# A change to a kernel

A Trainium2 kernel in raw Bass. Each change is traced through the code before it is run; then its result is given, and at the end why.

## The inputs

From the reference program:

~~~python
kernel_name = 'mk_seq_postln_d1_jaxref_r4_ce4fcf'
_drawn_inputs = setup_inputs
def setup_inputs(seed: int=0):
    np.random.seed(seed)
    _w = jnp.asarray
    def _L0_attn_setup():
        import jax, jax.numpy as jnp
        import numpy as np
        B, N, D = (2, 512, 256)
        H, FD, HD = (16, 16, 64)
        ENC = 128
        EPS = 1e-12
        RD = 4.0
        RRD = 2.0
        R2 = float(np.sqrt(2.0))
        def taylor_exp(x):
            x2 = (x[..., :, None] * x[..., None, :]).reshape(*x.shape[:-1], FD * FD) / R2
            return jnp.concatenate([jnp.ones_like(x[..., :1]), x / RRD, x2 / RD], axis=-1)
        key = jax.random.key(seed)
        ks = jax.random.split(key, 7)
        s = 1.0 / np.sqrt(D)
        x = jax.random.normal(ks[0], (B, N, D), dtype=jnp.float32)
        Wq = jax.random.normal(ks[1], (H * FD, D), dtype=jnp.float32) * s
        Wk = jax.random.normal(ks[2], (H * FD, D), dtype=jnp.float32) * s
        Wv = jax.random.normal(ks[3], (H * HD, D), dtype=jnp.float32) * s
        Wk_enc = jax.random.normal(ks[4], (H * FD, D), dtype=jnp.float32) * s
        Wv_enc = jax.random.normal(ks[5], (H * HD, D), dtype=jnp.float32) * s
        Wout = jax.random.normal(ks[6], (D, H * HD), dtype=jnp.float32) * s
        return {'x': x, 'Wq': Wq, 'Wk': Wk, 'Wv': Wv, 'Wk_enc': Wk_enc, 'Wv_enc': Wv_enc, 'Wout': Wout}
    _L0_attn_in = _L0_attn_setup()
    def _L0_ffn_setup():
        import jax, jax.numpy as jnp
        import numpy as np
        E, H, I = (8, 256, 1024)
        B, S = (4, 512)
        key = jax.random.key(seed)
        k0, k1, k2, k3 = jax.random.split(key, 4)
        s = 0.02
        return {'hidden_states': jax.random.normal(k0, (B, S, H), dtype=jnp.float32), 'w1': jax.random.normal(k1, (E, H, I), dtype=jnp.float32) * s, 'b1': jnp.zeros((E, I), dtype=jnp.float32), 'w2': jax.random.normal(k2, (E, I, H), dtype=jnp.float32) * s, 'b2': jnp.zeros((E, H), dtype=jnp.float32), 'wr': jax.random.normal(k3, (H, E), dtype=jnp.float32) * s, 'br': jnp.zeros((E,), dtype=jnp.float32)}
    _L0_ffn_in = _L0_ffn_setup()
    _d = {'L0_attn_x': _L0_attn_in['x'], 'L0_attn_Wq': _L0_attn_in['Wq'], 'L0_attn_Wk': _L0_attn_in['Wk'], 'L0_attn_Wv': _L0_attn_in['Wv'], 'L0_attn_Wk_enc': _L0_attn_in['Wk_enc'], 'L0_attn_Wv_enc': _L0_attn_in['Wv_enc'], 'L0_attn_Wout': _L0_attn_in['Wout'], 'L0_ffn_w1': _L0_ffn_in['w1'], 'L0_ffn_b1': _L0_ffn_in['b1'], 'L0_ffn_w2': _L0_ffn_in['w2'], 'L0_ffn_b2': _L0_ffn_in['b2'], 'L0_ffn_wr': _L0_ffn_in['wr'], 'L0_ffn_br': _L0_ffn_in['br']}
    _x0 = _d['L0_attn_x']
    _d['L0_attn_x'] = jax.random.normal(jax.random.fold_in(jax.random.key(seed), 1), (8, 512, 256), dtype=_x0.dtype)
    del _x0
    return _d
def setup_inputs(seed=0):
    import zlib
    import numpy as np
    out = dict(_drawn_inputs(seed))
    spreads = {'L0_ffn_b1': (0.0, 0.409), 'L0_ffn_b2': (0.0, 0.1), 'L0_ffn_br': (0.0, 0.1)}
    factors = {}
    for name, (base, spread) in spreads.items():
        noise = np.random.default_rng([zlib.crc32(name.encode()), seed]).standard_normal(out[name].shape)
        drawn = base * np.exp(spread * noise) if base else spread * noise
        out[name] = jnp.asarray(drawn.astype(out[name].dtype))
    for name, factor in factors.items():
        out[name] = (out[name] * factor).astype(out[name].dtype)
    return out
~~~

## The kernel

This version passes the check below. Parts that the changes do not touch are left out, as marked.

~~~python
from contextlib import ExitStack
import numpy as np
import concourse.bass as bass
from concourse import mybir
F32 = mybir.dt.float32
F32R = mybir.dt.float32r
BF16 = mybir.dt.bfloat16
I32 = mybir.dt.int32
ALU = mybir.AluOpType
ACT = mybir.ActivationFunctionType
AX = mybir.AxisListType
P = 128
B, N, D = 8, 512, 256
H, FD, HD = 16, 16, 64
NT = N // P
KD = D // P
PAIRS = H // 2
PM = 4
NK = N + P
E, I = 8, 1024
TOK = B * N
TT = TOK // P
IC = I // P
SLOTS = TT + E - 1
CQ = float(1.0 / (4.0 * np.sqrt(2.0)))
HALF_ROOT = float(np.sqrt(0.5))
EPS_Z, EPS_LN = 1e-12, 1e-5
SKIP = 2 * TOK
BLOCKS = [(NT, 0, 0), (0, 0, 512), (1, 128, 1024), (3, 384, 1408), (2, 256, 1536)]
HALVES = [(0, 1024), (1024, 1792)]
ONES = 32
RING = 2
USES = 42
U_Q, U_K, U_KE, U_V, U_YT, U_LG, U_HEAD = 0, 1, 2, 3, 8, 9, 10
def attention_and_experts(nc, xT_in, x_in, wqk_in, wv_in, wo_in, w1_in, b1_in, w2_in, b2_in, wr_in, br_in, out):
    ybuf = nc.dram_tensor("attention_rows", [TOK + 1, D], F32).ap()
    with ExitStack() as ctx:
        def sem(name):
            return ctx.enter_context(nc.semaphore(name))
        logits = ctx.enter_context(nc.sbuf_tensor("logits", [P, TT, E], F32))
        ident = ctx.enter_context(nc.sbuf_tensor("ident", [P, P], F32))
        attention(nc, sem, xT_in, x_in, wqk_in, wv_in, wo_in, wr_in, br_in, ybuf, logits, ident)
        experts(nc, sem, w1_in, b1_in, w2_in, b2_in, ybuf, logits, ident, out)
def attention(nc, sem, xT_in, x_in, wqk_in, wv_in, wo_in, wr_in, br_in, ybuf, logits, ident):
    with ExitStack() as ctx:
        def sb(name, shape, dt=F32):
            return ctx.enter_context(nc.sbuf_tensor(name, shape, dt))
        def ps(name, shape):
            return ctx.enter_context(nc.psum_tensor(name, shape, F32))
        wqk_h, wqk_l = sb("wqk_h", [P, 3, KD, D], F32R), sb("wqk_l", [P, 3, KD, D], F32R)
        wv_h, wv_l = sb("wv_h", [P, 2, KD, I], F32R), sb("wv_l", [P, 2, KD, I], F32R)
        wo = sb("wo", [P, PAIRS, D])
        wr = sb("wr", [P, KD, E])
        br = sb("br", [P, E])
# ... lines 55 to 59 left out
        kop = sb("kop", [P, RING, NK], F32R)
        raw = sb("raw", [P, 2, 1024])
        weights_h, weights_l = sb("weights_h", [P, 2, 1792], F32R), sb("weights_l", [P, 2, 1792], F32R)
        values_h = sb("values_h", [P, NT + 1, H, HD + ONES], F32R)
        values_l = sb("values_l", [P, NT + 1, H, HD], F32R)
        att = sb("att", [P, 2, N])
        denoms = sb("denoms", [P, 2, N])
        y = sb("y", [P, NT, D])
        xrow = raw[:, 1, :].rearrange("p (t d) -> p t d", t=NT)
        yT = raw[:, 0, :].rearrange("p (t n) -> p t n", n=P)
        stats = sb("stats", [P, NT, 6])
        mv = sb("mv", [P, NT, 2])
        sdev = sb("sdev", [P, NT])
        rstd = sb("rstd", [P, NT])
        one, minus_one = sb("one", [P, 1]), sb("minus_one", [P, 1])
        part_i = sb("part_i", [P, 1], I32)
        odd_i = sb("odd_i", [P, 1], I32)
        cq = sb("cq", [P, 2])
        zrow = sb("zrow", [1, D])
        slot = [ps("slot0", [P, 1024]), ps("slot1", [P, 1024])]
        osum = [ps("osum0", [P, N]), ps("osum1", [P, N])]
        ysum = ps("ysum", [P, NT * D])
        w_loaded = [sem("w_loaded0"), sem("w_loaded1")]
        small_loaded = sem("small_loaded")
        w_split = sem("w_split")
        consts = sem("consts")
        zeroed = sem("zeroed")
        masks = sem("masks")
        cq_ready = sem("cq_ready")
        xT_loaded, xrow_loaded = sem("xT_loaded"), sem("xrow_loaded")
        x_split = sem("x_split")
        slot_full = sem("slot_full")
        slot_free = [sem("slot_free0"), sem("slot_free1")]
        qk_hi, qk_lo = sem("qk_hi"), sem("qk_lo")
        op_ready = [sem(f"op_ready{i}") for i in range(RING)]
        v_hi = sem("v_hi")
        squared, masked, parts = sem("squared"), sem("masked"), sem("parts")
        o_full, copied, divided, att_used = sem("o_full"), sem("copied"), sem("divided"), sem("att_used")
        inverted = sem("inverted")
        y_step, sd_ready, y_ready = sem("y_step"), sem("sd_ready"), sem("y_ready")
        yT_ready = sem("yT_ready")
        y_stored = sem("y_stored")
        pool_passed, dve_passed = sem("pool_passed"), sem("dve_passed")
        CHUNKS = [(0, 0), (0, 1), (0, 2), (1, 0), (1, 1), (1, 2), (1, 3)]
        STEPS = 2 + 2 * NT
        FREED = U_HEAD // 2
        def use(it, u):
            if isinstance(it, int) and it == 0:
                return u if u < U_YT else u - 2
            if isinstance(it, int) and it == B:
                return B * USES - 2 + (u - U_YT)
            return it * USES + (u - 2)
        def batches(eng, body):
            body(0, True, False)
            with eng.Fori(1, B - 1) as it:
                body(it, False, False)
            body(B - 1, False, True)
        block = ctx.enter_context(nc.Block())
        @block.sync
        def _(sp):
            sp.dma_start(xT[:, :, :], xT_in[0]).then_inc(xT_loaded, 16)
            for n, (kind, c) in enumerate(CHUNKS):
                if n >= 2:
                    sp.wait_ge(w_split, 2 * (n - 1))
                src = wqk_in[:, c, :] if kind == 0 else wv_in[:, c, :]
                sp.dma_start(raw[:, n % 2, 0:src.shape[1]], src).then_inc(w_loaded[n % 2], 16)
            sp.dma_start(wo[:, :, :], wo_in).then_inc(small_loaded, 16)
            sp.dma_start(wr[:, :, :], wr_in).then_inc(small_loaded, 16)
            sp.dma_start(br[:, :], br_in.partition_broadcast(P)).then_inc(small_loaded, 16)
            sp.wait_ge(zeroed, 1)
            sp.dma_start(ybuf[0:1, :], zrow[:, :]).then_inc(small_loaded, 16)
            def body(it, first, last):
                sp.wait_ge(qk_hi, it * 4 + 4)
                sp.wait_ge(qk_lo, it * 4 + 4)
                for p in range(PAIRS):
                    m, r = p // PM, 32 * (p % PM)
                    if p >= RING:
                        sp.wait_ge(slot_full, use(it, U_HEAD + 4 * (p - RING) + 4))
                    elif not first:
                        sp.wait_ge(slot_full, use(it, U_HEAD + 4 * (p - RING + PAIRS) + 4) - USES)
                    for c in range(4):
                        sp.dma_start(kop[32 * c:32 * c + 32, p % RING, :].bitcast(F32),
                                     (kh, kl, kh, kl)[c][r:r + 32, m, :].bitcast(F32)).then_inc(op_ready[p % RING], 16)
                        sp.dma_start(qop[32 * c:32 * c + 32, p % RING, :, :].bitcast(F32),
                                     (qh, ql, ql, qh)[c][r:r + 32, m, :, :].bitcast(F32)).then_inc(op_ready[p % RING], 16)
                    if p == RING - 1:
                        if not last:
                            sp.wait_ge(x_split, it * 2 + 2)
                            sp.dma_start(xT[:, :, :], xT_in[it + 1]).then_inc(xT_loaded, 16)
                        if not first:
                            store(it - 1)
                sp.wait_ge(parts, it * (4 * H) + 4 * H)
                sp.dma_start(xrow[:, :, :], x_in[it]).then_inc(xrow_loaded, 16)
            def store(it):
                sp.wait_ge(y_ready, it * NT + NT)
                sp.dma_start(ybuf[1:TOK + 1, :].rearrange("(b t p) d -> b p t d", p=P, t=NT)[it],
                             y[:, :, :]).then_inc(y_stored, 16)
            batches(sp, body)
            store(B - 1)
            sp.wait_ge(y_stored, 16 * B)
            sp.wait_ge(small_loaded, 64)
        @block.gpsimd
        def _(pool):
            pool.memset(zrow[:, :], 0.0).then_inc(zeroed, 1)
            pool.iota(part_i[:, :], [[0, 1]], base=0, channel_multiplier=1).then_inc(consts, 1)
            pool.memset(ident[:, :], 0.0).then_inc(masks, 1)
            pool.memset(one[:, :], 1.0).then_inc(masks, 1)
            pool.memset(minus_one[:, :], -1.0).then_inc(masks, 1)
            pool.wait_ge(masks, 3)
            pool.tensor_copy(values_h[:, :, :, HD:HD + ONES].rearrange("p t h o -> p (t h) o"),
                             one[:, :].unsqueeze(2).to_broadcast([P, (NT + 1) * H, ONES])).then_inc(consts, 1)
            pool.affine_select(out=ident[:, :], in_=ident[:, :], compare_op=ALU.not_equal, fill=1.0, base=0,
                               pattern=[[-1, P]], channel_multiplier=1).then_inc(consts, 1)
            def split_x(b):
                pool.wait_ge(xT_loaded, b * 16 + 16)
                pool.sem_inc(pool_passed, 1)
                if not (isinstance(b, int) and b == 0):
                    pool.wait_ge(slot_full, use(b, U_V + NT + 1) - USES if not (isinstance(b, int) and b == 1)
                                 else use(0, U_V + NT) + 1)
                    pool.sem_inc(pool_passed, 1)
                pool.tensor_copy(xh[:, :, :], xT[:, :, :]).then_inc(x_split, 1)
                pool.wait_ge(x_split, b * 2 + 1)
                pool.tensor_tensor(xl[:, :, :], xT[:, :, :], xh[:, :, :].bitcast(F32), ALU.subtract).then_inc(x_split, 1)
            split_x(0)
            def body(it, first, last):
                def cut(k, a, blocks):
                    w = raw[:, k, a:a + blocks * P].rearrange("p (b c) -> p b c", b=blocks)
                    pool.affine_select(out=w, in_=w, compare_op=ALU.is_ge, fill=-0.5, base=0,
                                       pattern=[[0, blocks], [1, P]], channel_multiplier=-1).then_inc(masked, 1)
                def divide(p):
                    pool.wait_ge(copied, it * (3 * H) + (6 * p + 6))
                    pool.sem_inc(pool_passed, 1)
                    pool.tensor_tensor(denoms[:, p % 2, :], denoms[:, p % 2, :], minus_one[:, :].to_broadcast([P, N]),
                                       ALU.pow).then_inc(inverted, 1)
                    pool.wait_ge(inverted, it * PAIRS + (p + 1))
                    pool.tensor_tensor(att[:, p % 2, :], att[:, p % 2, :], denoms[:, p % 2, :],
                                       ALU.mult).then_inc(divided, 1)
                for h in range(H):
                    pool.wait_ge(squared, it * (2 * H) + (2 * h + 1))
                    pool.sem_inc(pool_passed, 1)
                    cut(0, 512, 1)
                    pool.wait_ge(squared, it * (2 * H) + (2 * h + 2))
                    pool.sem_inc(pool_passed, 1)
                    cut(1, 0, 1)
                    cut(1, 384, 2)
                    if h >= 2 and h % 2 == 0:
                        divide(h // 2 - 1)
                    if h == 8 and not last:
                        split_x(it + 1)
                divide(PAIRS - 1)
            batches(pool, body)
        @block.scalar
        def _(act):
            def body(it, first, last):
                def square(h):
                    for half, (a, b) in enumerate(HALVES):
                        u = U_HEAD + 2 * h + half
                        act.wait_ge(slot_full, use(it, u) + 1)
                        if h >= 1 or not first:
                            act.wait_ge(parts, it * (4 * H) + (4 * h - 2 + 2 * half))
                        act.activation(raw[:, half, 0:b - a], slot[half][:, 0:b - a], ACT.Square,
                                       bias=HALF_ROOT).then_inc(squared, 1)
                def copy_sums(h):
                    p, r = h // 2, HD * (h % 2)
                    act.wait_ge(o_full, it * H + (h + 1))
                    if p >= 2 or not first:
                        act.wait_ge(att_used, it * PAIRS + (p - 1))
                    act.activation(att[r:r + HD, p % 2, :], osum[h % 2][0:HD, :], ACT.Copy).then_inc(copied, 1)
                    for o in range(0, HD, ONES):
                        act.activation(denoms[r + o:r + o + ONES, p % 2, :], osum[h % 2][HD:HD + ONES, :],
                                       ACT.Identity, bias=EPS_Z).then_inc(copied, 1)
                act.wait_ge(slot_full, use(it, U_Q) + 1)
                if first:
                    act.wait_ge(cq_ready, 4)
                for s in range(2):
                    act.activation(qh[:, :, s, :], slot[0][:, :].rearrange("p (m n) -> p m n", m=2), ACT.Copy,
                                   scale=cq[:, s:s + 1]).then_inc(qk_hi, 1)
                act.wait_ge(slot_full, use(it, U_K) + 1)
                act.activation(kh[:, :, 0:N], slot[1][:, :].rearrange("p (m n) -> p m n", m=2),
                               ACT.Copy).then_inc(qk_hi, 1)
                act.wait_ge(slot_full, use(it, U_KE) + 1)
                act.activation(kh[:, :, N:NK], slot[0][:, 0:2 * P].rearrange("p (m n) -> p m n", m=2),
                               ACT.Copy).then_inc(qk_hi, 1)
                for t in range(NT + 1):
                    act.wait_ge(slot_full, use(it, U_V + t) + 1)
                    if t == 0 and not first:
                        act.wait_ge(o_full, it * H)
                    act.activation(values_h[:, t, :, 0:HD],
                                   slot[(U_V + t) % 2][:, :].rearrange("p (h d) -> p h d", h=H),
                                   ACT.Copy).then_inc(v_hi, 1)
                    if t == 2 and not first:
                        deviation(it - 1)
                for h in range(H):
                    square(h)
                    if h >= 1:
                        copy_sums(h - 1)
                copy_sums(H - 1)
            def deviation(b):
                act.wait_ge(y_step, b * STEPS + (STEPS - 1))
                act.activation(sdev[:, :], mv[:, :, 1], ACT.Sqrt, bias=EPS_LN).then_inc(sd_ready, 1)
            batches(act, body)
            deviation(B - 1)
        @block.vector
        def _(dve):
            dve.wait_ge(consts, 1)
            dve.tensor_scalar(odd_i[:, :], part_i[:, :], 4, 1, ALU.logical_shift_right,
# ... lines 266 to 268 left out
            dve.wait_ge(cq_ready, 2)
            dve.tensor_scalar(cq[:, 1:2], cq[:, 0:1], CQ, None, ALU.mult).then_inc(cq_ready, 1)
            dve.wait_ge(cq_ready, 3)
            dve.tensor_scalar(cq[:, 0:1], cq[:, 1:2], -1.0, CQ, ALU.mult, ALU.add).then_inc(cq_ready, 1)
            for n, (kind, c) in enumerate(CHUNKS):
                hi, lo = (wqk_h, wqk_l) if kind == 0 else (wv_h, wv_l)
                if kind == 0:
                    hi, lo = hi[:, c, :, :].rearrange("p k n -> p (k n)"), lo[:, c, :, :].rearrange("p k n -> p (k n)")
                else:
                    hi, lo = hi[:, c // 2, c % 2, :], lo[:, c // 2, c % 2, :]
                src = raw[:, n % 2, 0:hi.shape[1]]
                dve.wait_ge(w_loaded[n % 2], 16 * (n // 2 + 1))
                dve.tensor_copy(hi, src).then_inc(w_split, 1)
                dve.wait_ge(w_split, 2 * n + 1)
                dve.tensor_tensor(lo, src, hi.bitcast(F32), ALU.subtract).then_inc(w_split, 1)
            dve.wait_ge(cq_ready, 4)
            def body(it, first, last):
                def low(dst, src, factor, hi, ready, free):
                    dve.wait_ge(qk_hi, it * 4 + max(ready, 2))
                    op = dve.scalar_tensor_tensor(dst, src, factor, hi.bitcast(F32), ALU.mult, ALU.subtract)
                    op.then_inc(qk_lo, 1)
                    if free is not None:
                        dve.wait_ge(qk_lo, it * 4 + ready)
                        dve.sem_inc(slot_free[free], 1)
                def low_values(t):
                    dve.wait_ge(v_hi, it * (NT + 1) + (t + 1))
                    u = U_V + t
                    dve.tensor_tensor(values_l[:, t, :, :], slot[u % 2][:, :].rearrange("p (h d) -> p h d", h=H),
                                      values_h[:, t, :, 0:HD].bitcast(F32), ALU.subtract).then_inc(slot_free[u % 2], 1)
                def split_weights(h):
                    for k, (a, b) in enumerate(HALVES):
                        dve.wait_ge(masked, it * (3 * H) + (3 * h + 1 + 2 * k))
                        if (h >= 2 or not first) and k == 0:
                            dve.wait_ge(o_full, it * H + (h - 1))
                        src = raw[:, k, 0:b - a]
                        dve.tensor_scalar(weights_h[:, h % 2, a:b], src, 0.5, None, ALU.add).then_inc(parts, 1)
                        dve.wait_ge(parts, it * (4 * H) + (4 * h + 2 * k + 1))
                        dve.scalar_tensor_tensor(weights_l[:, h % 2, a:b], src, 0.5,
                                                 weights_h[:, h % 2, a:b].bitcast(F32), ALU.add,
                                                 ALU.subtract).then_inc(parts, 1)
                m2 = "p (m n) -> p m n"
                for s in range(2):
                    low(ql[:, :, s, :], slot[0][:, :].rearrange(m2, m=2), cq[:, s:s + 1], qh[:, :, s, :],
                        1 + s, 0 if s else None)
                low(kl[:, :, 0:N], slot[1][:, :].rearrange(m2, m=2), 1.0, kh[:, :, 0:N], 3, 1)
                low(kl[:, :, N:NK], slot[0][:, 0:2 * P].rearrange(m2, m=2), 1.0, kh[:, :, N:NK], 4, 0)
                low_values(0)
                low_values(1)
                if not first:
                    moments(it - 1)
                low_values(2)
                if not first:
                    normalise(it - 1)
                low_values(3)
                low_values(4)
                if not first:
                    logits_of(it, it - 1)
                for h in range(H):
                    split_weights(h)
            def moments(b):
                dve.wait_ge(att_used, b * PAIRS + PAIRS)
                dve.wait_ge(xrow_loaded, b * 16 + 16)
                if not (isinstance(b, int) and b == 0):
                    dve.wait_ge(y_stored, b * 16)
                dve.tensor_tensor(y[:, :, :], ysum[:, :].rearrange("p (t d) -> p t d", t=NT), xrow[:, :, :],
                                  ALU.add).then_inc(y_step, 1)
                dve.wait_ge(y_step, b * STEPS + 1)
                for t in range(NT):
                    dve.bn_stats(stats[:, t, :], y[:, t, :]).then_inc(y_step, 1)
                dve.wait_ge(y_step, b * STEPS + (1 + NT))
                dve.sem_inc(dve_passed, 1)
                for t in range(NT):
                    dve.bn_aggr(mv[:, t, :], stats[:, t, :]).then_inc(y_step, 1)
            def normalise(b):
                dve.wait_ge(sd_ready, b + 1)
                dve.reciprocal(rstd[:, :], sdev[:, :]).then_inc(y_step, 1)
                dve.wait_ge(y_step, b * STEPS + STEPS)
                for t in range(NT):
                    dve.tensor_scalar(y[:, t, :], y[:, t, :], mv[:, t, 0:1], rstd[:, t:t + 1], ALU.subtract,
                                      ALU.mult).then_inc(y_ready, 1)
            def logits_of(it, b):
                dve.wait_ge(slot_full, use(it, U_YT) + 1)
                dve.tensor_copy(yT[:, :, :], slot[0][:, :].rearrange("p (t n) -> p t n", n=P)).then_inc(yT_ready, 1)
                dve.wait_ge(yT_ready, b + 1)
                dve.sem_inc(slot_free[0], 1)
                dve.wait_ge(slot_full, use(it, U_LG) + 1)
                dve.tensor_tensor(logits[:, bass.ts(b, NT), :], slot[1][:, 0:NT * E].rearrange("p (t e) -> p t e", e=E),
                                  br[:, :].unsqueeze(1).to_broadcast([P, NT, E]), ALU.add).then_inc(slot_free[1], 1)
            batches(dve, body)
            moments(B - 1)
# ... lines 359 to 361 left out
        def _(pe):
            def three(dst, wh, wl, vh, vl):
                parts = [(wh, vh), (wh, vl), (wl, vh)]
                for n, (a, b) in enumerate((a, b) for a in range(3) for b in range(KD)):
                    last = pe.matmul(dst, parts[a][0](b), parts[a][1](b), start=(n == 0), stop=(n == 3 * KD - 1))
                return last
            def take(it, u):
                if isinstance(it, int) and it == 0:
                    if u >= 2:
                        pe.wait_ge(slot_free[u % 2], u // 2)
                elif u < 2 or (isinstance(it, int) and it == B):
                    pe.wait_ge(squared, it * (2 * H))
                else:
                    pe.wait_ge(slot_free[u % 2], it * FREED + (u // 2 - 1))
# ... lines 376 to 383 left out
            def router(it, b):
# ... lines 385 to 390 left out
                last.then_inc(slot_full, 1)
            def output(it, p):
                pe.wait_ge(divided, it * PAIRS + (p + 1))
                if p == 0 and not (isinstance(it, int) and it == 0):
                    pe.wait_ge(y_step, it * STEPS - (STEPS - 1))
                for t in range(NT):
                    last = pe.matmul(ysum[:, t * D:(t + 1) * D], att[:, p % 2, t * P:(t + 1) * P], wo[:, p, :],
                                     start=(p == 0 and t % 2 == 0), stop=(p == PAIRS - 1), skip_group_check=True)
                    if t == NT - 1:
                        last.then_inc(att_used, 1)
            def body(it, first, last_batch):
# ... lines 402 to 409 left out
                def project_values(t):
# ... lines 411 to 418 left out
                    last.then_inc(slot_full, 1)
                def scores(h, half):
                    p = h // 2
                    if h % 2 == 0 and half == 0:
                        pe.wait_ge(op_ready[p % RING], it * (128 * PAIRS // RING) + 128 * (p // RING + 1))
                    if h == 0:
                        pe.wait_ge(slot_free[half], it * FREED + (FREED - 1))
                    else:
                        pe.wait_ge(squared, it * (2 * H) + (2 * h + half - 1))
                    off = HALVES[half][0]
                    for j, q0, col in BLOCKS[2 * half:2 * half + 2 + half]:
                        k0 = j * P
                        last = pe.matmul(slot[half][:, col - off:col - off + N - q0], kop[:, p % RING, k0:k0 + P],
                                         qop[:, p % RING, h % 2, q0:N], start=True, stop=True)
                    last.then_inc(slot_full, 1)
                def weigh(h, half):
                    pe.wait_ge(parts, it * (4 * H) + (4 * h + 2 * half + 2))
                    if half == 0 and (h >= 2 or not first):
                        pe.wait_ge(copied, it * (3 * H) + (3 * h - 3))
                    for n, (j, q0, col) in enumerate(BLOCKS[2 * half:2 * half + 2 + half]):
                        vh = values_h[:, j, h, :]
                        wh, wl = weights_h[:, h % 2, col:col + N - q0], weights_l[:, h % 2, col:col + N - q0]
                        dst = osum[h % 2][0:HD + ONES, :]
                        pe.matmul(dst[:, q0:N], vh, wh, start=(half == 0 and n == 0), stop=False)
                        pe.matmul(dst[0:HD, q0:N], values_l[:, j, h, :], wh, start=False, stop=False)
                        last = pe.matmul(dst[:, q0:N], vh, wl, start=False, stop=(half == 1 and n == 2))
                    if half == 1:
                        last.then_inc(o_full, 1)
                if first:
                    pe.wait_ge(w_split, 6)
                pe.wait_ge(x_split, it * 2 + 2)
                project_qk(U_Q, 0, N, 0)
                project_qk(U_K, 1, N, 1)
                project_qk(U_KE, 2, P, 0)
                if first:
                    pe.wait_ge(w_split, 2 * len(CHUNKS))
                    pe.wait_ge(small_loaded, 64)
# ... lines 456 to 458 left out
                for t in range(NT + 1):
                    project_values(t)
                if not first:
                    transposed_rows(it, it - 1)
                    router(it, it - 1)
                scores(0, 0)
                scores(0, 1)
                for h in range(H):
                    if h + 1 < H:
                        scores(h + 1, 0)
                    weigh(h, 0)
                    if h + 1 < H:
                        scores(h + 1, 1)
                    weigh(h, 1)
                    if h >= 2 and h % 2 == 0:
                        output(it, h // 2 - 1)
            def last_output(b):
                output(b, PAIRS - 1)
            batches(pe, body)
            last_output(B - 1)
            transposed_rows(B, B - 1)
            router(B, B - 1)
def experts(nc, sem, w1_in, b1_in, w2_in, b2_in, ybuf, logits, ident, out):
    with ExitStack() as ctx:
        def sb(name, shape, dt=F32):
            return ctx.enter_context(nc.sbuf_tensor(name, shape, dt))
        def ps(name, shape):
            return ctx.enter_context(nc.psum_tensor(name, shape, F32))
# ... lines 487 to 503 left out
LOADED_EARLY = 2
def load_expert(sp, e, w1, w2, w1_in, w2_in, w_sem):
    sp.dma_start(w1[:, e, :, :], w1_in[:, e, :, :]).then_inc(w_sem[e % 2], 16)
    sp.dma_start(w2[:, e, :, :], w2_in[:, e, :, :]).then_inc(w_sem[e % 2], 16)
def route(nc, ctx, sem, w_seq, table_loaded, w_sem, routed, w1, w2, b1, b2, w1_in, w2_in, b1_in, b2_in,
          logits, row_index, out_index, gates, expert_of):
    def sb(name, shape, dt=F32):
        return ctx.enter_context(nc.sbuf_tensor(name, shape, dt))
    def ps(name, shape):
        return ctx.enter_context(nc.psum_tensor(name, shape, F32))
# ... lines 514 to 517 left out
    before = sb("before", [P, P], BF16)
# ... lines 519 to 558 left out
    def _(sp):
        sp.dma_start(b1[:, :], b1_in).then_inc(table_loaded, 16)
        sp.dma_start(b2[:, :], b2_in.partition_broadcast(P)).then_inc(table_loaded, 16)
        for e in range(LOADED_EARLY):
            load_expert(sp, e, w1, w2, w1_in, w2_in, w_sem)
        sp.wait_ge(table_loaded, 32)
    @block.gpsimd
    def _(pool):
        pool.iota(falling[:, :], [[-1, E]], base=E, channel_multiplier=0,
                  allow_small_or_imprecise_dtypes=True).then_inc(made, 1)
        pool.iota(tile_starts[:, :], [[P, TT]], base=0, channel_multiplier=0,
                  allow_small_or_imprecise_dtypes=True).then_inc(made, 1)
        pool.iota(count128[:, :], [[1, P]], base=0, channel_multiplier=0,
                  allow_small_or_imprecise_dtypes=True).then_inc(made, 1)
        pool.iota(token1[:, :], [[P, TT]], base=1, channel_multiplier=1,
                  allow_small_or_imprecise_dtypes=True).then_inc(made, 1)
        pool.memset(ones32[:, :], 1.0).then_inc(made, 1)
        pool.memset(ones[:, :], 1.0).then_inc(made, 1)
        pool.memset(before[:, :], 1.0).then_inc(made, 1)
        pool.wait_ge(made, 7)
        pool.affine_select(out=before[:, :], in_=before[:, :], compare_op=ALU.is_gt, fill=0.0, base=0,
                           pattern=[[1, P]], channel_multiplier=-1).then_inc(made, 1)
    @block.scalar
    def _(act):
        act.wait_ge(exp_in, 1)
        act.activation(gate[:, :], second[:, :], ACT.Exp).then_inc(exp_out, 1)
    @block.tensor
    def _(pe):
        pe.wait_ge(made, 8)
        pe.wait_ge(counted, 1)
        flat = hotb[:, :, :].rearrange("p t e -> p (t e)")
        pe.matmul(ranks[:, :], before[:, :], flat, start=True, stop=True)
        pe.matmul(totals[:, :], ones[:, :], flat, start=True, stop=True).then_inc(counted, 1)
        pe.wait_ge(placed, 1)
        for t in range(TT):
            last = pe.matmul(found[:, :], in_row[:, t, :], carried[:, t, :, :].rearrange("p a s -> p (a s)"),
                             start=(t == 0), stop=(t == TT - 1))
        last.then_inc(found_all, 1)
    @block.vector
    def _(dve):
        n = [0]
        def after(op):
            n[0] += 1
            op.then_inc(step, 1)
            dve.wait_ge(step, n[0])
        def over_e(ap):
            return ap.unsqueeze(2).to_broadcast([P, TT, E])
        def over_t(ap):
            return ap.unsqueeze(1).to_broadcast([P, TT, E])
        dve.wait_ge(made, 8)
        after(dve.tensor_reduce(top[:, :], logits[:, :, :], AX.X, ALU.max))
# ... lines 610 to 613 left out
        after(dve.tensor_copy(hotb[:, :, :], hot[:, :, :]))
        dve.sem_inc(counted, 1)
        after(dve.scalar_tensor_tensor(rest[:, :, :], hot[:, :, :], -3.0e38, logits[:, :, :], ALU.mult, ALU.add))
        after(dve.tensor_reduce(second[:, :], rest[:, :, :], AX.X, ALU.max))
        after(dve.tensor_tensor(second[:, :], second[:, :], top[:, :], ALU.subtract))
        dve.sem_inc(exp_in, 1)
        dve.wait_ge(counted, 2)
        by_tile = totals[:, :].rearrange("p (t e) -> p t e", e=E)
        for e in range(E):
            op = dve.tensor_tensor_scan(cum[:, e, :], ones32[:, :], by_tile[:, :, e], 0.0, ALU.mult, ALU.add)
            if e < E - 1:
                n[0] += 1
                op.then_inc(step, 1)
        after(op)
        after(dve.tensor_tensor(more[:, :, :], cum[:, :, TT - 1:TT].to_broadcast([P, E, TT]),
                                tile_starts[:, :].unsqueeze(1).to_broadcast([P, E, TT]), ALU.is_gt))
        after(dve.tensor_reduce(used[:, :], more[:, :, :], AX.X, ALU.add))
        after(dve.tensor_scalar(used[:, :], used[:, :], 1.0, None, ALU.max))
        after(dve.tensor_tensor_scan(last_slot[:, :], ones32[:, 0:E], used[:, :], 0.0, ALU.mult, ALU.add))
        after(dve.tensor_tensor(first_row[:, :], last_slot[:, :], used[:, :], ALU.subtract))
        after(dve.tensor_scalar(first_row[:, :], first_row[:, :], float(P), None, ALU.mult))
        after(dve.tensor_tensor(place[:, :, :], cum[:, :, :].rearrange("p e t -> p t e"), by_tile, ALU.subtract))
        after(dve.tensor_tensor(place[:, :, :], place[:, :, :], ranks[:, :].rearrange("p (t e) -> p t e", e=E),
                                ALU.add))
        after(dve.tensor_tensor(place[:, :, :], place[:, :, :], over_t(first_row[:, :]), ALU.add))
        after(dve.tensor_tensor(place[:, :, :], place[:, :, :], hot[:, :, :], ALU.mult))
        after(dve.tensor_reduce(pos[:, :], place[:, :, :], AX.X, ALU.add))
        after(dve.tensor_copy(pos_i[:, :], pos[:, :]))
        after(dve.tensor_scalar(slot_i[:, :], pos_i[:, :], 7, None, ALU.logical_shift_right))
        after(dve.tensor_scalar(row_i[:, :], pos_i[:, :], P - 1, None, ALU.bitwise_and))
        after(dve.tensor_copy(slot_f[:, :], slot_i[:, :]))
        after(dve.tensor_copy(row_f[:, :], row_i[:, :]))
        after(dve.tensor_tensor(in_row[:, :, :], count128[:, :].unsqueeze(1).to_broadcast([P, TT, P]),
                                row_f[:, :].unsqueeze(2).to_broadcast([P, TT, P]), ALU.is_equal))
        after(dve.tensor_tensor(in_slot[:, :, :], count128[:, 0:SLOTS].unsqueeze(1).to_broadcast([P, TT, SLOTS]),
                                slot_f[:, :].unsqueeze(2).to_broadcast([P, TT, SLOTS]), ALU.is_equal))
        dve.wait_ge(exp_out, 1)
        after(dve.tensor_scalar(gate[:, :], gate[:, :], 1.0, None, ALU.add))
        after(dve.reciprocal(gate[:, :], gate[:, :]))
        after(dve.tensor_tensor(carried[:, :, 0, :], in_slot[:, :, :],
                                token1[:, :].unsqueeze(2).to_broadcast([P, TT, SLOTS]), ALU.mult))
        after(dve.tensor_tensor(carried[:, :, 1, :], in_slot[:, :, :],
                                gate[:, :].unsqueeze(2).to_broadcast([P, TT, SLOTS]), ALU.mult))
        dve.sem_inc(placed, 1)
        after(dve.tensor_tensor(passed[:, :, :], count128[:, 0:SLOTS].unsqueeze(2).to_broadcast([P, SLOTS, E - 1]),
                                last_slot[:, 0:E - 1].unsqueeze(1).to_broadcast([P, SLOTS, E - 1]), ALU.is_ge))
        after(dve.tensor_reduce(expert_f[:, :], passed[:, :, :], AX.X, ALU.add))
        after(dve.tensor_copy(expert_of[:, :], expert_f[:, :]))
        dve.wait_ge(found_all, 1)
        after(dve.tensor_copy(row_index[:, :], found[:, 0:SLOTS]))
        after(dve.tensor_copy(gates[:, :], found[:, SLOTS:2 * SLOTS]))
        after(dve.tensor_scalar(empty[:, :], found[:, 0:SLOTS], 0.0, float(SKIP + 1), ALU.is_equal, ALU.mult))
        after(dve.scalar_tensor_tensor(index_f[:, :], found[:, 0:SLOTS], -1.0, empty[:, :], ALU.add, ALU.add))
        after(dve.tensor_copy(out_index[:, :], index_f[:, :]))
        dve.sem_inc(routed, 1)
def run_experts(nc, ctx, sem, w_seq, w1, w2, b1, b2, row_index, out_index, gates, expert_of,
                ybuf, ident, out, w_sem, w1_in, w2_in):
    RING = 4
    UNROLL = 4
    PEELED = 3
    def sb(name, shape, dt=F32):
        return ctx.enter_context(nc.sbuf_tensor(name, shape, dt))
    def ps(name, shape):
        return ctx.enter_context(nc.psum_tensor(name, shape, F32))
# ... lines 678 to 704 left out
    NORM = 4
    FINAL = 4
# ... lines 707 to 715 left out
    def expert(eng, s):
        return eng.value_load(expert_of[0:1, bass.ds(s, 1)], min_val=0, max_val=E - 1)
    block = ctx.enter_context(nc.Block())
    @block.sync
    def _(sp):
        for e in range(LOADED_EARLY, E):
            load_expert(sp, e, w1, w2, w1_in, w2_in, w_sem)
            sp.wait_ge(w_sem[(e - 1) % 2], 32 * ((e - 1) // 2 + 1))
            if e - 1 == LOADED_EARLY - 1:
                sp.sem_inc(w_seq, LOADED_EARLY)
            else:
                sp.sem_inc(w_seq, 1)
        sp.wait_ge(w_sem[(E - 1) % 2], 32 * ((E - 1) // 2 + 1))
        sp.sem_inc(w_seq, 1)
    @block.gpsimd
    def _(pool):
        pool.memset(eps[:, :], EPS_LN).then_inc(ready_consts, 1)
        pool.memset(minus_half[:, :], -0.5).then_inc(ready_consts, 1)
        pool.wait_ge(ready_consts, 2)
        def gather(s, k):
            pool.tensor_copy(rows_col[:, k % RING:k % RING + 1], row_index[:, bass.ds(s, 1)]).then_inc(indexed, 1)
            pool.wait_ge(indexed, s + 1)
            pool.sem_inc(passed, 1)
            pool.indirect_dma_start(rows[:, k % RING, :], None, ybuf[:, :],
                                    bass.IndirectOffsetOnAxis(ap=rows_col[:, k % RING:k % RING + 1], axis=0))\
                .then_inc(gathered[k % RING], 16)
        def finish(s, k):
            p = k % 2
            if not (isinstance(s, int) and s < 2):
                pool.wait_ge(scattered[p], (s - p) * 8)
                pool.sem_inc(passed, 1)
            pool.tensor_copy(out_col[:, p:p + 1], out_index[:, bass.ds(s, 1)]).then_inc(final_step, 1)
            pool.wait_ge(norm_step, s * NORM + NORM)
            pool.tensor_tensor(rs[:, p:p + 1], mv[:, p, 1:2], eps[:, :], ALU.add).then_inc(final_step, 1)
            pool.wait_ge(final_step, s * FINAL + 2)
            pool.tensor_tensor(rs[:, p:p + 1], rs[:, p:p + 1], minus_half[:, :], ALU.pow).then_inc(final_step, 1)
            pool.wait_ge(final_step, s * FINAL + 3)
            pool.tensor_tensor(final[:, p, :], centred[:, p, :], rs[:, p:p + 1].to_broadcast([P, D]),
                               ALU.mult).then_inc(final_step, 1)
            pool.wait_ge(final_step, s * FINAL + 4)
            pool.sem_inc(passed, 1)
            pool.indirect_dma_start(out, bass.IndirectOffsetOnAxis(ap=out_col[:, p:p + 1], axis=0), final[:, p, :],
                                    None, bounds_check=TOK - 1, oob_is_err=False).then_inc(scattered[p], 16)
        for s in range(3):
            gather(s, s)
        finish(0, 0)
        gather(3, 3)
        with pool.Fori(0, (SLOTS - 7) // UNROLL) as i:
            for j in range(UNROLL):
                gather(i * UNROLL + (4 + j), 4 + j)
                finish(i * UNROLL + (1 + j), 1 + j)
        for s in range(SLOTS - 6, SLOTS):
            if s + 3 < SLOTS:
                gather(s + 3, s + 3)
            finish(s, s)
        for p in range(2):
            pool.wait_ge(scattered[p], 16 * ((SLOTS + 1 - p) // 2))
    @block.scalar
    def _(act):
        def turn(s, k):
            act.wait_ge(turned_full, s + 1)
            if not (isinstance(s, int) and s < 2):
                act.wait_ge(up_full, s - 1)
            act.activation(rowsT[:, k % 2, :, :], turned[:, :].rearrange("p (k n) -> p k n", k=KD),
                           ACT.Copy).then_inc(rowsT_ready, 1)
        def body(s, k):
            if not (isinstance(s, int) and s == SLOTS - 1):
                turn(s + 1, k + 1)
            e = expert(act, s)
            act.wait_ge(upT_full, s + 1)
            if not (isinstance(s, int) and s < 2):
                act.wait_ge(down_full, s - 1)
            for c in range(IC):
                act.activation(active[:, k % 2, c, :], upT[:, c * P:(c + 1) * P], ACT.Gelu,
                               bias=b1[:, bass.ds(e * IC + c, 1)]).then_inc(active_ready, 1)
        turn(0, 0)
        steps(act, body)
    @block.vector
    def _(dve):
        def residual(s, k):
            p = k % 2
            e = expert(dve, s)
            dve.wait_ge(down_full, s + 1)
            if not (isinstance(s, int) and s < 2):
                dve.wait_ge(final_step, s * FINAL - FINAL)
            dve.tensor_tensor(result[:, p, :], down[p][:, :], b2[:, bass.ds(e * D, D)], ALU.add).then_inc(down_read, 1)
            dve.wait_ge(down_read, s + 1)
            dve.scalar_tensor_tensor(result[:, p, :], result[:, p, :], gates[:, bass.ds(s, 1)], rows[:, k % RING, :],
                                     ALU.mult, ALU.add).then_inc(norm_step, 1)
            dve.wait_ge(norm_step, s * NORM + 1)
            dve.bn_stats(stats[:, p, :], result[:, p, :]).then_inc(norm_step, 1)
            dve.wait_ge(norm_step, s * NORM + 2)
            dve.sem_inc(dve_passed, 1)
            dve.bn_aggr(mv[:, p, :], stats[:, p, :]).then_inc(norm_step, 1)
            dve.wait_ge(norm_step, s * NORM + 3)
            dve.tensor_scalar(centred[:, p, :], result[:, p, :], mv[:, p, 0:1], None,
                              ALU.subtract).then_inc(norm_step, 1)
        def body(s, k):
            dve.wait_ge(up_full, s + 1)
            if not (isinstance(s, int) and s < 2):
                dve.wait_ge(upT_full, s - 1)
            dve.tensor_copy(inner[:, k % 2, :], up[:, :]).then_inc(inner_ready, 1)
            if not (isinstance(s, int) and s == 0):
                residual(s - 1, k - 1)
        steps(dve, body)
        residual(SLOTS - 1, SLOTS - 1)
    @block.tensor
    def _(pe):
        def turn(s, k):
            pe.wait_ge(gathered[k % RING], (s - k % RING) * (16 // RING) + 16)
            if not (isinstance(s, int) and s == 0):
                pe.wait_ge(rowsT_ready, s)
            for c in range(KD):
                last = pe.transpose(turned[:, c * P:(c + 1) * P], rows[:, k % RING, c * P:(c + 1) * P], ident[:, :])
            last.then_inc(turned_full, 1)
        def second(s, k):
            e = expert(pe, s)
            pe.wait_ge(active_ready, s * IC + IC)
            if not (isinstance(s, int) and s < 2):
                pe.wait_ge(down_read, s - 1)
            for c in range(IC):
                last = pe.matmul(down[k % 2][:, :], active[:, k % 2, c, :], w2[:, bass.ds(e, 1), c, :].rearrange(
                    "p o d -> p (o d)"), start=(c == 0), stop=(c == IC - 1))
            last.then_inc(down_full, 1)
        def body(s, k):
            e = expert(pe, s)
            pe.wait_ge(w_seq, e + 1)
            pe.wait_ge(rowsT_ready, s + 1)
            if not (isinstance(s, int) and s == 0):
                pe.wait_ge(inner_ready, s)
            for h in range(I // 512):
                for c in range(KD):
                    last = pe.matmul(up[:, h * 512:(h + 1) * 512], rowsT[:, k % 2, c, :],
                                     w1[:, bass.ds(e, 1), c, h * 512:(h + 1) * 512].rearrange("p o d -> p (o d)"),
                                     start=(c == 0), stop=(c == KD - 1))
            last.then_inc(up_full, 1)
            if not (isinstance(s, int) and s == SLOTS - 1):
                turn(s + 1, k + 1)
            if not (isinstance(s, int) and s == 0):
                second(s - 1, k - 1)
            pe.wait_ge(inner_ready, s + 1)
            if not (isinstance(s, int) and s == 0):
                pe.wait_ge(active_ready, s * IC)
            for c in range(IC):
                last = pe.transpose(upT[:, c * P:(c + 1) * P], inner[:, k % 2, c * P:(c + 1) * P], ident[:, :])
            last.then_inc(upT_full, 1)
        turn(0, 0)
        steps(pe, body)
        second(SLOTS - 1, SLOTS - 1)
_OUT = (B, N, D)
def kernel(**inputs):
# ... lines 867 to 871 left out
    def by_row(w):
        return w.T.reshape(KD, P, w.shape[0]).transpose(1, 0, 2)
# ... lines 874 to 890 left out
    args = [nc.dram_tensor(k, v.shape, mybir.dt.from_np(v.dtype), kind="ExternalInput").ap() for k, v in arrays.items()]
    out = nc.dram_tensor("out", _OUT, F32, kind="ExternalOutput").ap()
# ... lines 893 to 896 left out
~~~

## The check

Each version is built for the chip and then run in the instruction-level simulator with its race detector on. The run must end, and the outputs must be finite and agree with the reference within bounds. A version can fail by a data race, a semaphore race, a deadlock, NaN or inf, wrong values, a read of memory that it has not written, or a refusal by the build. The simulator fills memory that was never written with NaN and refuses most reads of bytes that still belong to an earlier tile.

## Change 1, to the kernel above

~~~diff
--- before.py
+++ after.py
@@ -71,7 +71,7 @@
         mv = sb("mv", [P, NT, 2])
         sdev = sb("sdev", [P, NT])
         rstd = sb("rstd", [P, NT])
-        one, minus_one = sb("one", [P, 1]), sb("minus_one", [P, 1])
+        one = sb("one", [P, 1])
         part_i = sb("part_i", [P, 1], I32)
         odd_i = sb("odd_i", [P, 1], I32)
         cq = sb("cq", [P, 2])
@@ -94,6 +94,7 @@
         op_ready = [sem(f"op_ready{i}") for i in range(RING)]
         v_hi = sem("v_hi")
         squared, masked, parts = sem("squared"), sem("masked"), sem("parts")
+        w_hi = sem("w_hi")
         o_full, copied, divided, att_used = sem("o_full"), sem("copied"), sem("divided"), sem("att_used")
         inverted = sem("inverted")
         y_step, sd_ready, y_ready = sem("y_step"), sem("sd_ready"), sem("y_ready")
@@ -148,7 +149,7 @@
                             sp.dma_start(xT[:, :, :], xT_in[it + 1]).then_inc(xT_loaded, 16)
                         if not first:
                             store(it - 1)
-                sp.wait_ge(parts, it * (4 * H) + 4 * H)
+                sp.wait_ge(parts, it * (2 * H) + 2 * H)
                 sp.dma_start(xrow[:, :, :], x_in[it]).then_inc(xrow_loaded, 16)
             def store(it):
                 sp.wait_ge(y_ready, it * NT + NT)
@@ -164,8 +165,7 @@
             pool.iota(part_i[:, :], [[0, 1]], base=0, channel_multiplier=1).then_inc(consts, 1)
             pool.memset(ident[:, :], 0.0).then_inc(masks, 1)
             pool.memset(one[:, :], 1.0).then_inc(masks, 1)
-            pool.memset(minus_one[:, :], -1.0).then_inc(masks, 1)
-            pool.wait_ge(masks, 3)
+            pool.wait_ge(masks, 2)
             pool.tensor_copy(values_h[:, :, :, HD:HD + ONES].rearrange("p t h o -> p (t h) o"),
                              one[:, :].unsqueeze(2).to_broadcast([P, (NT + 1) * H, ONES])).then_inc(consts, 1)
             pool.affine_select(out=ident[:, :], in_=ident[:, :], compare_op=ALU.not_equal, fill=1.0, base=0,
@@ -187,10 +187,6 @@
                     pool.affine_select(out=w, in_=w, compare_op=ALU.is_ge, fill=-0.5, base=0,
                                        pattern=[[0, blocks], [1, P]], channel_multiplier=-1).then_inc(masked, 1)
                 def divide(p):
-                    pool.wait_ge(copied, it * (3 * H) + (6 * p + 6))
-                    pool.sem_inc(pool_passed, 1)
-                    pool.tensor_tensor(denoms[:, p % 2, :], denoms[:, p % 2, :], minus_one[:, :].to_broadcast([P, N]),
-                                       ALU.pow).then_inc(inverted, 1)
                     pool.wait_ge(inverted, it * PAIRS + (p + 1))
                     pool.tensor_tensor(att[:, p % 2, :], att[:, p % 2, :], denoms[:, p % 2, :],
                                        ALU.mult).then_inc(divided, 1)
@@ -211,14 +207,21 @@
         @block.scalar
         def _(act):
             def body(it, first, last):
-                def square(h):
-                    for half, (a, b) in enumerate(HALVES):
+                def square(h, half):
+                        a, b = HALVES[half]
                         u = U_HEAD + 2 * h + half
                         act.wait_ge(slot_full, use(it, u) + 1)
                         if h >= 1 or not first:
-                            act.wait_ge(parts, it * (4 * H) + (4 * h - 2 + 2 * half))
+                            act.wait_ge(parts, it * (2 * H) + (2 * h - 1 + half))
                         act.activation(raw[:, half, 0:b - a], slot[half][:, 0:b - a], ACT.Square,
                                        bias=HALF_ROOT).then_inc(squared, 1)
+                def high_weights(h):
+                    a, b = HALVES[1]
+                    act.wait_ge(masked, it * (3 * H) + (3 * h + 3))
+                    if h >= 2 or not first:
+                        act.wait_ge(o_full, it * H + (h - 1))
+                    act.activation(weights_h[:, h % 2, a:b], raw[:, 1, 0:b - a], ACT.Identity,
+                                   bias=0.5).then_inc(w_hi, 1)
                 def copy_sums(h):
                     p, r = h // 2, HD * (h % 2)
                     act.wait_ge(o_full, it * H + (h + 1))
@@ -250,9 +253,11 @@
                     if t == 2 and not first:
                         deviation(it - 1)
                 for h in range(H):
-                    square(h)
+                    square(h, 0)
+                    square(h, 1)
                     if h >= 1:
                         copy_sums(h - 1)
+                    high_weights(h)
                 copy_sums(H - 1)
             def deviation(b):
                 act.wait_ge(y_step, b * STEPS + (STEPS - 1))
@@ -297,15 +302,19 @@
                                       values_h[:, t, :, 0:HD].bitcast(F32), ALU.subtract).then_inc(slot_free[u % 2], 1)
                 def split_weights(h):
                     for k, (a, b) in enumerate(HALVES):
-                        dve.wait_ge(masked, it * (3 * H) + (3 * h + 1 + 2 * k))
-                        if (h >= 2 or not first) and k == 0:
-                            dve.wait_ge(o_full, it * H + (h - 1))
                         src = raw[:, k, 0:b - a]
-                        dve.tensor_scalar(weights_h[:, h % 2, a:b], src, 0.5, None, ALU.add).then_inc(parts, 1)
-                        dve.wait_ge(parts, it * (4 * H) + (4 * h + 2 * k + 1))
+                        if k == 0:
+                            dve.wait_ge(masked, it * (3 * H) + (3 * h + 1))
+                            if h >= 2 or not first:
+                                dve.wait_ge(o_full, it * H + (h - 1))
+                            dve.tensor_scalar(weights_h[:, h % 2, a:b], src, 0.5, None, ALU.add).then_inc(w_hi, 1)
+                        dve.wait_ge(w_hi, it * (2 * H) + (2 * h + k + 1))
                         dve.scalar_tensor_tensor(weights_l[:, h % 2, a:b], src, 0.5,
                                                  weights_h[:, h % 2, a:b].bitcast(F32), ALU.add,
                                                  ALU.subtract).then_inc(parts, 1)
+                def invert(p):
+                    dve.wait_ge(copied, it * (3 * H) + (6 * p + 6))
+                    dve.reciprocal(denoms[:, p % 2, :], denoms[:, p % 2, :]).then_inc(inverted, 1)
                 m2 = "p (m n) -> p m n"
                 for s in range(2):
                     low(ql[:, :, s, :], slot[0][:, :].rearrange(m2, m=2), cq[:, s:s + 1], qh[:, :, s, :],
@@ -325,6 +334,9 @@
                     logits_of(it, it - 1)
                 for h in range(H):
                     split_weights(h)
+                    if h >= 3 and h % 2 == 1:
+                        invert((h - 3) // 2)
+                invert(PAIRS - 1)
             def moments(b):
                 dve.wait_ge(att_used, b * PAIRS + PAIRS)
                 dve.wait_ge(xrow_loaded, b * 16 + 16)
@@ -432,7 +444,7 @@
                                          qop[:, p % RING, h % 2, q0:N], start=True, stop=True)
                     last.then_inc(slot_full, 1)
                 def weigh(h, half):
-                    pe.wait_ge(parts, it * (4 * H) + (4 * h + 2 * half + 2))
+                    pe.wait_ge(parts, it * (2 * H) + (2 * h + half + 1))
                     if half == 0 and (h >= 2 or not first):
                         pe.wait_ge(copied, it * (3 * H) + (3 * h - 3))
                     for n, (j, q0, col) in enumerate(BLOCKS[2 * half:2 * half + 2 + half]):
~~~

### Trace

1. The diff, hunk by hunk.
 - `minus_one` is dropped: 4 bytes per partition of SBUF.
 - Semaphore `w_hi` is added.
 - The SP wait on `parts` goes from 64 to 32 per batch.
 - Pool start-up: one memset goes, and `masks` is awaited at 2.
 - Pool `divide(p)`: the wait on `copied` and the `pow` on `denoms` go; it now opens with the wait on `inverted`.
 - ACT: `square(h, half)` has new `parts` counts; `high_weights(h)` writes `weights_h[:, h % 2, 1024:1792]` from `raw[:, 1, 0:768]` and increments `w_hi`; the loop order is square, square, copy_sums(h-1), high_weights(h).
 - DVE: `split_weights` writes only the first half of `weights_h` and increments `w_hi`; `parts` counts only low halves; `invert(p)` does a reciprocal on `denoms` and increments `inverted`, after odd heads from 3 and once after the loop.
 - PE: `weigh` has a new `parts` count.

2. `minus_one` and `masks`. The remaining memsets incrementing `masks` are `ident` and `one`, so 2 is the full count. The only printed reader of `minus_one` was the removed `pow`. This closes with `pool.wait_ge(masks, 2)`.

3. `parts` recount. DVE increments it once per (h, half) through the `weights_l` instruction, so 2 per head and 32 per batch.
 - `weigh(h, half)` needs 2h+half+1: `weigh(0,0)` asks 1, `weigh(0,1)` asks 2, `weigh(15,1)` asks 32.
 - `square(h, half)` needs the low split of head h-1 on the same half: 2(h-1)+half+1 = 2h-1+half, matching the new line. At h=0 of batch 1, half 0, it asks 32-1 = 31, which is half 0 of head 15.
 - SP asks 32 before loading `xrow` over `raw[:, 1, :]`.
 The question for `raw[:, 1]` is whether a parts count also covers ACT's new read of that half. The `weights_l` increment for half 1 follows `dve.wait_ge(w_hi, ... 2h + 2)`, which needs both increments of head h, so it does. The counts agree.

4. `high_weights` operands. ACT reads SBUF float32 and writes SBUF F32R, as the existing `values_h` activations do from PSUM. Identity with a float bias is used in `copy_sums`. The Trainium skill's ScalarE page says scale and bias may be immediates or per-partition pointers, so 0.5 is a legal value for the engine. No verdict is drawn on how the builder supplies a float bias. Does the overwrite of `weights_h` wait for its readers? At h=2 it waits for `o_full` 1, the last matmul of head 0, which used the same slot. That closes.

5. `w_hi` has two incrementing engines. DVE increments after its half 0 write, then waits for `2h + 1`; ACT increments after half 1, gated by `masked >= 3h+3`. For h=0, DVE starts at `masked` 1 and ACT at `masked` 3. Does anything keep ACT's increment behind DVE's? `high_weights(0)` waits for nothing that DVE produces for head 0's half 0. If DVE lags, ACT brings `w_hi` to 1, and the wait for 1 passes with `dve.tensor_scalar(weights_h[:, h % 2, a:b]...)` still in flight. The following `scalar_tensor_tensor` would then read those bytes. The skill's Vector engine page says that the drain does not make a same-engine read after write safe without a semaphore. So this wait can be met by a different increment: a semaphore ambiguity, already at head 0, although at the likely pace DVE starts two cuts earlier and arrives first. This stays open as a fault.

6. ACT order. `copy_sums(h-1)` waits for `o_full` h, hence for `weigh(h-1, 1)`, hence for `parts` 2h, hence for `w_hi` 2h, hence for `high_weights(h-1)`, issued one iteration earlier. PE issues `scores(h,1)` before `weigh(h-1,1)`, so `square(h,1)` can pass. Heads 0, 1 and 2 flow on this cycle.

7. Inversion against division. The Pool loop is unaltered: at each h it waits for `squared`, makes three cuts (three `masked` increments), then `if h >= 2 and h % 2 == 0: divide(h // 2 - 1)`. Trace batch 0:
 - Pool h=0: `masked` 3. h=1: 6. h=2: 9, then `divide(0)`.
 - `divide(0)` now begins with `pool.wait_ge(inverted, it * PAIRS + (p + 1))`, that is `inverted >= 1`.
 - `inverted` is incremented only by DVE's `invert`. In the DVE loop: h=0, 1, 2 do `split_weights` with no invert. The test `h >= 3 and h % 2 == 1` is first true at h=3, giving `invert(0)`, placed after `split_weights(3)`.
 - `split_weights(3)` opens with `dve.wait_ge(masked, 3 * 3 + 1)`, that is `masked >= 10`.
 - The tenth `masked` increment is Pool's `cut(0, 512, 1)` of h=3, which Pool issues after `divide(0)`.
 Pool at `inverted >= 1` waits for DVE; DVE at `masked >= 10` waits for Pool.

8. Can anything open that cycle? No other engine increments `masked` or `inverted`. Each engine has one instruction stream, and Pool's h=3 cut stands behind the blocked wait. Before the change `divide(0)` waited for `copied >= 6`, which needs only heads 0 and 1 on ACT, PE and DVE; that chain asks for no cut of head 3. The new placement does. The cycle holds on every schedule, in the first batch.

9. Remaining places. `invert(0)` would wait for `copied` 6 (both heads of the pair), and `reciprocal` in place on SBUF float32 is legal on DVE. `divide` drops its own wait on `copied`, but the wait on `inverted` carries it, since `invert` waited for `copied`. A later pair is never reached: with the first batch stuck, Pool never gets to head 3.

10. Weighing. Two faults were found. The `w_hi` wait (step 5) is ambiguous from head 0, and a detector that flags unordered increments could name it before the run stops; at the likely pace its value is met by the intended increment. The Pool and DVE cycle (step 7) is certain on every schedule, at the third head of batch 0. The forecast is a hang there, with the semaphore race as the chief alternative.

Verdict before the run: it deadlocks (chance of passing: 2 in 100).

### Result

The version failed with a semaphore race.

~~~text
SemaphoreRace: Activation (I-1199) increments semaphore 122:w_hi from 1 to 2 and is not ordered after DVE (I-2209)'s wait for it >= 1, which can be met by DVE (I-2207) (incremented it to 1) and also by this update: on hardware the wait may pass after either.
~~~

## Trying a fix

Step 5 found it: ACT's I-1199 and DVE's I-2207 both increment `w_hi`, so DVE's wait I-2209 for 1 has two sources. Each half needs its own semaphore, counted once per head. Step 7's cycle stands too: `invert` must follow the even head after which `divide` runs.

~~~diff
--- before.py
+++ after.py
@@ -95,5 +95,5 @@
         v_hi = sem("v_hi")
         squared, masked, parts = sem("squared"), sem("masked"), sem("parts")
-        w_hi = sem("w_hi")
+        w_hi = [sem("w_hi0"), sem("w_hi1")]
         o_full, copied, divided, att_used = sem("o_full"), sem("copied"), sem("divided"), sem("att_used")
         inverted = sem("inverted")
@@ -222,5 +222,5 @@
                         act.wait_ge(o_full, it * H + (h - 1))
                     act.activation(weights_h[:, h % 2, a:b], raw[:, 1, 0:b - a], ACT.Identity,
-                                   bias=0.5).then_inc(w_hi, 1)
+                                   bias=0.5).then_inc(w_hi[1], 1)
                 def copy_sums(h):
                     p, r = h // 2, HD * (h % 2)
@@ -308,6 +308,6 @@
                             if h >= 2 or not first:
                                 dve.wait_ge(o_full, it * H + (h - 1))
-                            dve.tensor_scalar(weights_h[:, h % 2, a:b], src, 0.5, None, ALU.add).then_inc(w_hi, 1)
-                        dve.wait_ge(w_hi, it * (2 * H) + (2 * h + k + 1))
+                            dve.tensor_scalar(weights_h[:, h % 2, a:b], src, 0.5, None, ALU.add).then_inc(w_hi[0], 1)
+                        dve.wait_ge(w_hi[k], it * H + (h + 1))
                         dve.scalar_tensor_tensor(weights_l[:, h % 2, a:b], src, 0.5,
                                                  weights_h[:, h % 2, a:b].bitcast(F32), ALU.add,
@@ -335,6 +335,6 @@
                 for h in range(H):
                     split_weights(h)
-                    if h >= 3 and h % 2 == 1:
-                        invert((h - 3) // 2)
+                    if h >= 2 and h % 2 == 0:
+                        invert(h // 2 - 1)
                 invert(PAIRS - 1)
             def moments(b):
~~~

Each wait on `w_hi[k]` now counts one engine, and ACT's next increment follows DVE's previous low split through `parts`. After `split_weights(2)`, `copied` is already 6, because `copy_sums(1)` precedes `high_weights(2)`; `invert(0)` then releases `divide(0)` before DVE asks for the tenth `masked`. Pairs 0 to 6 invert at heads 2 to 14, and pair 7 after the loop. One more semaphore is used. The remaining risk is an ordering that the first fault hid at a batch edge. Chance of passing: 87 in 100.

The patched version passed the check.

The pass confirms the two edits together; it tests neither alone, and the patched version was not run on a chip. The patch cures the fault and gives up no part of the change; DVE only inverts each of pairs 0 to 6 one head earlier. "`invert` must follow the even head" is too strong: moving Pool's `divide` behind the next head's cuts is another place to mend the cycle.

## Why change 1 failed

For a wait for at least a count on a semaphore that is raised by 1 at a time, as here, an increment that it did not count is safe only when ordered after the wait or after the increments that it counted; ACT's was neither. The message says that ACT's update is not ordered after the wait and that either update can meet it. Before the change the wait was on `parts`, which DVE alone incremented.

A chip could be harmed: if ACT led, the low split could start with the high write unfinished.

The trace in hindsight. Step 5 reached the cause, but step 10 ranked it wrongly: "at the likely pace its value is met by the intended increment". It assumed that the pace would spare the wait. The message shows that pace exactly, DVE taking the count to 1, and the checker still objects. Step 10 also let a certain hang outrank a fault met earlier: the ambiguity stands on the first use of `w_hi`, at head 0, while the cycle of step 7 needs Pool at head 2 and DVE at head 3.

The recount of step 7 holds, but the hang itself was never run: the first run stopped before it, and the patched version opens the cycle. Step 8's chain for `copied >= 6`, "needs only heads 0 and 1", is too short: ACT issues `square(2, 0)` and `square(2, 1)` before `copy_sums(1)`, and PE issues `scores(2, 1)` before `weigh(1, 1)`, so it also takes in head 2's scores and squares. It still asks for no cut of head 3.

To carry over. When a change splits one producer into two engines that increment the same semaphore, check for each wait whether the other engine's increment is ordered after it, or after the increments that it counted; the intended one arriving first does not satisfy this checker. Rank such a fault by the first trip that uses the semaphore.
